# Extra warm-up matmuls inside the first and second attention blocks to keep TensorE busy

A Trainium2 kernel in raw Bass, reviewed for correctness before it was run.

## The reference

~~~python
import numpy as np
import jax
import jax.numpy as jnp
def _softmax(x, axis=-1):
    return jax.nn.softmax(x, axis=axis)
def _gelu(x):
    return jax.nn.gelu(x, approximate=True)
def _silu(x):
    return jax.nn.silu(x)
def _sigmoid(x):
    return jax.nn.sigmoid(x)
def _layernorm(x, axis=-1, eps=1e-05):
    m = jnp.mean(x, axis=axis, keepdims=True)
    v = jnp.var(x, axis=axis, keepdims=True)
    return (x - m) / jnp.sqrt(v + eps)
def _scatter_add(tgt, idx, src, axis=0):
    return tgt.at[idx].add(src)
def _segment_sum(src, seg, n):
    return jax.ops.segment_sum(src, seg, n)
kernel_name = 'mk_conv_preact_d2_conv_nhwc768_r4_8ce5f4'
def setup_inputs(seed: int=0):
    np.random.seed(seed)
    _w = jnp.asarray
    def _rec_inputs():
        import jax
        import jax.numpy as jnp
        _gk = jax.random.key(seed)
        x = -0.0005963 + 1.001 * jax.random.normal(jax.random.fold_in(_gk, 1), (1, 16, 16, 192), jnp.float32)
        return x
    x = _rec_inputs()
    def _L0_conv_setup():
        import jax, jax.numpy as jnp
        import numpy as np
        NUM_HEADS = 12
        HEAD_DIM = 16
        DIM = NUM_HEADS * HEAD_DIM
        EPS = 1e-05
        def layer_norm(x, g, b):
            m = jnp.mean(x, axis=-1, keepdims=True)
            v = jnp.mean(jnp.square(x - m), axis=-1, keepdims=True)
            return (x - m) * jax.lax.rsqrt(v + EPS) * g + b
        def dwconv3x3(x, w):
            return jax.lax.conv_general_dilated(x, w, window_strides=(1, 1), padding=[(1, 1), (1, 1)], dimension_numbers=('NHWC', 'HWIO', 'NHWC'), feature_group_count=x.shape[-1])
        key = jax.random.key(seed)
        ks = jax.random.split(key, 16)
        d = {}
        d['x'] = jax.random.normal(ks[0], (1, 16, 16, DIM), jnp.float32)
        d['w_qkv'] = jax.random.normal(ks[1], (3 * DIM, DIM), jnp.float32) * 0.02
        d['b_qkv'] = jnp.zeros((3 * DIM,), jnp.float32)
        d['w_pool_q'] = jax.random.normal(ks[2], (3, 3, 1, HEAD_DIM), jnp.float32) * 0.1
        d['w_pool_k'] = jax.random.normal(ks[3], (3, 3, 1, HEAD_DIM), jnp.float32) * 0.1
        d['w_pool_v'] = jax.random.normal(ks[4], (3, 3, 1, HEAD_DIM), jnp.float32) * 0.1
        d['g_q'] = jnp.ones((HEAD_DIM,), jnp.float32)
        d['b_q'] = jnp.zeros((HEAD_DIM,), jnp.float32)
        d['g_k'] = jnp.ones((HEAD_DIM,), jnp.float32)
        d['b_k'] = jnp.zeros((HEAD_DIM,), jnp.float32)
        d['g_v'] = jnp.ones((HEAD_DIM,), jnp.float32)
        d['b_v'] = jnp.zeros((HEAD_DIM,), jnp.float32)
        d['rel_pos_h'] = jax.random.normal(ks[5], (127, HEAD_DIM), jnp.float32) * 0.02
        d['rel_pos_w'] = jax.random.normal(ks[6], (127, HEAD_DIM), jnp.float32) * 0.02
        d['w_proj'] = jax.random.normal(ks[7], (DIM, DIM), jnp.float32) * 0.02
        d['b_proj'] = jnp.zeros((DIM,), jnp.float32)
        return d
    _L0_conv_all = _L0_conv_setup()
    _L0_conv_in = {k: v for k, v in _L0_conv_all.items() if k in ('w_qkv', 'b_qkv', 'w_pool_q', 'w_pool_k', 'w_pool_v', 'g_q', 'b_q', 'g_k', 'b_k', 'g_v', 'b_v', 'rel_pos_h', 'rel_pos_w', 'w_proj', 'b_proj')}
    del _L0_conv_all
    def _L1_conv_setup():
        import jax, jax.numpy as jnp
        import numpy as np
        NUM_HEADS = 12
        FACT_S = 1.0
        DIM = 192
        RANK = 16
        HGRID = 48
        def get_rel_pos(q_size, k_size, rel_pos):
            q_coords = jnp.arange(q_size)[:, None] * max(k_size / q_size, 1.0)
            k_coords = jnp.arange(k_size)[None, :] * max(q_size / k_size, 1.0)
            rel = (q_coords - k_coords + (k_size - 1) * max(q_size / k_size, 1.0)).astype(jnp.int32)
            return rel_pos[rel]
        key = jax.random.key(seed)
        ks = jax.random.split(key, 10)
        w = 1.0 / np.sqrt(DIM)
        return {'x': jax.random.normal(ks[0], (1, HGRID, HGRID, DIM), jnp.float32), 'qkv_w': jax.random.normal(ks[1], (DIM, 3 * DIM), jnp.float32) * w, 'qkv_b': jnp.zeros((3 * DIM,), jnp.float32), 'FacTu_w': jax.random.normal(ks[2], (DIM, RANK), jnp.float32) * w, 'q_facts_w': jax.random.normal(ks[3], (RANK, RANK), jnp.float32) * 0.25, 'v_facts_w': jax.random.normal(ks[4], (RANK, RANK), jnp.float32) * 0.25, 'FacTv_w': jax.random.normal(ks[5], (RANK, DIM), jnp.float32) * 0.25, 'rel_pos_h': jax.random.normal(ks[6], (2 * HGRID - 1, DIM // NUM_HEADS), jnp.float32) * 0.02, 'rel_pos_w': jax.random.normal(ks[7], (2 * HGRID - 1, DIM // NUM_HEADS), jnp.float32) * 0.02, 'proj_w': jax.random.normal(ks[8], (DIM, DIM), jnp.float32) * w, 'proj_b': jnp.zeros((DIM,), jnp.float32)}
    _L1_conv_all = _L1_conv_setup()
    _L1_conv_in = {k: v for k, v in _L1_conv_all.items() if k in ('qkv_w', 'qkv_b', 'FacTu_w', 'q_facts_w', 'v_facts_w', 'FacTv_w', 'rel_pos_h', 'rel_pos_w', 'proj_w', 'proj_b')}
    del _L1_conv_all
    return {'x': x, 'L0_conv_w_qkv': _L0_conv_in['w_qkv'], 'L0_conv_b_qkv': _L0_conv_in['b_qkv'], 'L0_conv_w_pool_q': _L0_conv_in['w_pool_q'], 'L0_conv_w_pool_k': _L0_conv_in['w_pool_k'], 'L0_conv_w_pool_v': _L0_conv_in['w_pool_v'], 'L0_conv_g_q': _L0_conv_in['g_q'], 'L0_conv_b_q': _L0_conv_in['b_q'], 'L0_conv_g_k': _L0_conv_in['g_k'], 'L0_conv_b_k': _L0_conv_in['b_k'], 'L0_conv_g_v': _L0_conv_in['g_v'], 'L0_conv_b_v': _L0_conv_in['b_v'], 'L0_conv_rel_pos_h': _L0_conv_in['rel_pos_h'], 'L0_conv_rel_pos_w': _L0_conv_in['rel_pos_w'], 'L0_conv_w_proj': _L0_conv_in['w_proj'], 'L0_conv_b_proj': _L0_conv_in['b_proj'], 'L1_conv_qkv_w': _L1_conv_in['qkv_w'], 'L1_conv_qkv_b': _L1_conv_in['qkv_b'], 'L1_conv_FacTu_w': _L1_conv_in['FacTu_w'], 'L1_conv_q_facts_w': _L1_conv_in['q_facts_w'], 'L1_conv_v_facts_w': _L1_conv_in['v_facts_w'], 'L1_conv_FacTv_w': _L1_conv_in['FacTv_w'], 'L1_conv_rel_pos_h': _L1_conv_in['rel_pos_h'], 'L1_conv_rel_pos_w': _L1_conv_in['rel_pos_w'], 'L1_conv_proj_w': _L1_conv_in['proj_w'], 'L1_conv_proj_b': _L1_conv_in['proj_b']}
def reference(x, L0_conv_w_qkv, L0_conv_b_qkv, L0_conv_w_pool_q, L0_conv_w_pool_k, L0_conv_w_pool_v, L0_conv_g_q, L0_conv_b_q, L0_conv_g_k, L0_conv_b_k, L0_conv_g_v, L0_conv_b_v, L0_conv_rel_pos_h, L0_conv_rel_pos_w, L0_conv_w_proj, L0_conv_b_proj, L1_conv_qkv_w, L1_conv_qkv_b, L1_conv_FacTu_w, L1_conv_q_facts_w, L1_conv_v_facts_w, L1_conv_FacTv_w, L1_conv_rel_pos_h, L1_conv_rel_pos_w, L1_conv_proj_w, L1_conv_proj_b):
    import jax
    import jax.numpy as jnp
    def _L0_conv_ref(x, w_qkv, b_qkv, w_pool_q, w_pool_k, w_pool_v, g_q, b_q, g_k, b_k, g_v, b_v, rel_pos_h, rel_pos_w, w_proj, b_proj):
        import jax, jax.numpy as jnp
        import numpy as np
        NUM_HEADS = 12
        HEAD_DIM = 16
        DIM = NUM_HEADS * HEAD_DIM
        EPS = 1e-05
        def layer_norm(x, g, b):
            m = jnp.mean(x, axis=-1, keepdims=True)
            v = jnp.mean(jnp.square(x - m), axis=-1, keepdims=True)
            return (x - m) * jax.lax.rsqrt(v + EPS) * g + b
        def dwconv3x3(x, w):
            return jax.lax.conv_general_dilated(x, w, window_strides=(1, 1), padding=[(1, 1), (1, 1)], dimension_numbers=('NHWC', 'HWIO', 'NHWC'), feature_group_count=x.shape[-1])
        B, H, W, _ = x.shape
        nh, hd = (NUM_HEADS, HEAD_DIM)
        scale = hd ** (-0.5)
        qkv = x @ w_qkv.T + b_qkv
        qkv = qkv.reshape(B, H, W, 3, nh, hd).transpose(3, 0, 4, 1, 2, 5)
        qkv = qkv.reshape(3, B * nh, H, W, hd)
        q, k, v = (qkv[0], qkv[1], qkv[2])
        q = layer_norm(dwconv3x3(q, w_pool_q), g_q, b_q)
        k = layer_norm(dwconv3x3(k, w_pool_k), g_k, b_k)
        v = layer_norm(dwconv3x3(v, w_pool_v), g_v, b_v)
        ori_q = q
        qf = q.reshape(B * nh, H * W, hd)
        kf = k.reshape(B * nh, H * W, hd)
        vf = v.reshape(B * nh, H * W, hd)
        attn = jnp.einsum('bqc,bkc->bqk', qf * scale, kf)
        coords = jnp.arange(H)
        rel_idx = coords[:, None] - coords[None, :] + (H - 1)
        Rh = rel_pos_h[rel_idx]
        Rw = rel_pos_w[rel_idx]
        r_q = qf.reshape(B * nh, H, W, hd)
        rel_h = jnp.einsum('bhwc,hkc->bhwk', r_q, Rh)
        rel_w = jnp.einsum('bhwc,wkc->bhwk', r_q, Rw)
        attn = attn.reshape(B * nh, H, W, H, W) + rel_h[:, :, :, :, None] + rel_w[:, :, :, None, :]
        attn = jax.nn.softmax(attn.reshape(B * nh, H * W, H * W), axis=-1)
        o = attn @ vf
        o = o.reshape(B * nh, H, W, hd) + ori_q
        o = o.reshape(B, nh, H, W, hd).transpose(0, 2, 3, 1, 4).reshape(B, H, W, nh * hd)
        return o @ w_proj.T + b_proj
    def _L1_conv_ref(x, qkv_w, qkv_b, FacTu_w, q_facts_w, v_facts_w, FacTv_w, rel_pos_h, rel_pos_w, proj_w, proj_b):
        import jax, jax.numpy as jnp
        import numpy as np
        NUM_HEADS = 12
        FACT_S = 1.0
        DIM = 192
        RANK = 16
        HGRID = 48
        def get_rel_pos(q_size, k_size, rel_pos):
            q_coords = jnp.arange(q_size)[:, None] * max(k_size / q_size, 1.0)
            k_coords = jnp.arange(k_size)[None, :] * max(q_size / k_size, 1.0)
            rel = (q_coords - k_coords + (k_size - 1) * max(q_size / k_size, 1.0)).astype(jnp.int32)
            return rel_pos[rel]
        B, H, W, C = x.shape
        nH = NUM_HEADS
        hd = C // nH
        scale = hd ** (-0.5)
        qkv = x @ qkv_w + qkv_b
        u = x @ FacTu_w
        new_q = u @ q_facts_w @ FacTv_w * FACT_S
        new_v = u @ v_facts_w @ FacTv_w * FACT_S
        qkv = qkv.at[..., :C].add(new_q).at[..., 2 * C:].add(new_v)
        qkv = qkv.reshape(B, H * W, 3, nH, hd).transpose(2, 0, 3, 1, 4)
        qkv = qkv.reshape(3, B * nH, H * W, hd)
        q, k, v = (qkv[0], qkv[1], qkv[2])
        attn = jnp.einsum('bqc,bkc->bqk', q * scale, k)
        Rh = get_rel_pos(H, H, rel_pos_h)
        Rw = get_rel_pos(W, W, rel_pos_w)
        r_q = q.reshape(B * nH, H, W, hd)
        rel_h = jnp.einsum('bhwc,hkc->bhwk', r_q, Rh)
        rel_w = jnp.einsum('bhwc,wkc->bhwk', r_q, Rw)
        attn = (attn.reshape(B * nH, H, W, H, W) + rel_h[:, :, :, :, None] + rel_w[:, :, :, None, :]).reshape(B * nH, H * W, H * W)
        attn = jax.nn.softmax(attn, axis=-1)
        out = attn @ v
        out = out.reshape(B, nH, H, W, hd).transpose(0, 2, 3, 1, 4).reshape(B, H, W, C)
        return out @ proj_w + proj_b
    def _gn(v, G=32, eps=1e-05):
        B_, H_, W_, C_ = v.shape
        g = v.reshape(B_, H_, W_, G, C_ // G)
        m = jnp.mean(g, axis=(1, 2, 4), keepdims=True)
        s = jnp.var(g, axis=(1, 2, 4), keepdims=True)
        return ((g - m) / jnp.sqrt(s + eps)).reshape(v.shape)
    def _ln_c(v, eps=1e-06):
        m = jnp.mean(v, axis=-1, keepdims=True)
        s = jnp.var(v, axis=-1, keepdims=True)
        return (v - m) / jnp.sqrt(s + eps)
    def _ln_t(v, eps=1e-05):
        m = jnp.mean(v, axis=-1, keepdims=True)
        s = jnp.var(v, axis=-1, keepdims=True)
        return (v - m) / jnp.sqrt(s + eps)
    def _to_tokens(v):
        B_, H_, W_, C_ = v.shape
        return v.reshape(B_, H_ * W_, C_)
    def _from_tokens(t, like):
        return t.reshape(like.shape)
    x = x + _L0_conv_ref(_gn(x), L0_conv_w_qkv, L0_conv_b_qkv, L0_conv_w_pool_q, L0_conv_w_pool_k, L0_conv_w_pool_v, L0_conv_g_q, L0_conv_b_q, L0_conv_g_k, L0_conv_b_k, L0_conv_g_v, L0_conv_b_v, L0_conv_rel_pos_h, L0_conv_rel_pos_w, L0_conv_w_proj, L0_conv_b_proj)
    x = x + _L1_conv_ref(_gn(x), L1_conv_qkv_w, L1_conv_qkv_b, L1_conv_FacTu_w, L1_conv_q_facts_w, L1_conv_v_facts_w, L1_conv_FacTv_w, L1_conv_rel_pos_h, L1_conv_rel_pos_w, L1_conv_proj_w, L1_conv_proj_b)
    return x
_drawn_inputs = setup_inputs
def setup_inputs(seed=0):
    import zlib
    import numpy as np
    out = dict(_drawn_inputs(seed))
    spreads = {'L0_conv_b_qkv': (0.0, 0.1),
     'L0_conv_g_q': (1.0, 0.2),
     'L0_conv_b_q': (0.0, 0.1),
     'L0_conv_g_k': (1.0, 0.6),
     'L0_conv_b_k': (0.0, 0.8),
     'L0_conv_g_v': (1.0, 0.6),
     'L0_conv_b_v': (0.0, 0.1),
     'L0_conv_b_proj': (0.0, 0.1),
     'L1_conv_qkv_b': (0.0, 0.1),
     'L1_conv_proj_b': (0.0, 0.1)}
    factors = {'L0_conv_w_pool_k': 2.7,
     'L0_conv_rel_pos_h': 8.0,
     'L0_conv_rel_pos_w': 8.0,
     'L1_conv_rel_pos_h': 2.893,
     'L1_conv_rel_pos_w': 3.014}
    for name, (base, spread) in spreads.items():
        noise = np.random.default_rng([zlib.crc32(name.encode()), seed]).standard_normal(out[name].shape)
        drawn = base * np.exp(spread * noise) if base else spread * noise
        out[name] = jnp.asarray(drawn.astype(out[name].dtype))
    for name, factor in factors.items():
        out[name] = (out[name] * factor).astype(out[name].dtype)
    return out
~~~

## The kernel before

This version passed the check below.

Parts that the change does not touch are left out, as marked.

~~~python
from contextlib import ExitStack
import concourse.bass as bass
from concourse import mybir
F32 = mybir.dt.float32
F32R = mybir.dt.float32r
ALU = mybir.AluOpType
ACT = mybir.ActivationFunctionType
AXX = mybir.AxisListType.X
SIDE = 16
TOK = SIDE * SIDE
DIM = 192
HEADS = 12
HD = DIM // HEADS
HALF = DIM // 2
GROUP = 6
QT = TOK // 128
HG = HEADS // 4
PAIRS = HEADS // 2
PARITY = (slice(0, 64), slice(64, 128))
REL = 2 * SIDE - 1
PADDED = SIDE + 2
TAPS = 9
EPS = 1e-5
D_SPLIT = 5
A, B, D, C, E = range(5)
PARTS = {
# ... lines 27 to 32 left out
ROWS = {A: 128, B: 128, D: 128, C: 128, E: 64}
ID0, CEN0, AVG0, SUM0 = 0, 128, 256, 384
NCST = SUM0 + 128
# ... lines 36 to 38 left out
MASK = 63
GRP0 = 65
NVEC = GRP0 + HALF
# ... lines 42 to 45 left out
def attention_blocks(nc, x_t, w_qkv0, w_qkv1, consts, hots, vectors, neg_hot, rel, lora, biases, v_bias1, w_proj, w_proj_q, out_t):
    with ExitStack() as ctx:
        def sb(name, shape, dt=F32):
            return ctx.enter_context(nc.sbuf_tensor(name, shape, dt))
        def sem(name):
            return ctx.enter_context(nc.semaphore(name))
# ... lines 52 to 108 left out
        bank = [ctx.enter_context(nc.psum_tensor(f"bank{i}", [128, 512], F32)) for i in range(8)]
        ring = [bank[1], bank[4], bank[6], bank[0]]
        key_banks = [bank[2], bank[3], bank[2], bank[3]] * 2 + [bank[2], bank[3], bank[4], bank[0]]
        pick_banks = {(0, 0): (bank[6], bank[0]), (0, 1): (bank[2],), (0, 2): (bank[5], bank[5]),
                      (1, 0): (bank[6], bank[0]), (1, 1): (bank[5], bank[3]), (1, 2): (bank[5], bank[5])}
        mt_ps = bank[2][0:66, 0:TOK]
        y_ps = [bank[7][0:HALF, 0:TOK], bank[6][0:HALF, 0:TOK]]
        rows_ps = [bank[7][:, 0:DIM], bank[6][:, 0:DIM]]
        o_ps = [bank[i][:, 0:TOK] for i in (5, 1, 5)]
        sum_ps = [bank[i][:, 0:TOK] for i in (5, 1, 3)]
        qkv_ps = [bank[i][:, 0:TOK] for i in range(5)]
        qkv1_ps = [bank[i][:, 0:TOK] for i in (0, 3, 2)]
        cen_ps = {t: bank[i][:, 0:TOK] for t, i in ((A, 0), (B, 5), (D, 5), (C, 7), (E, 7))}
        var_ps = {t: bank[i][:, c:c + TOK] for t, i, c in ((A, 1, 0), (B, 1, 0), (D, 5, TOK), (C, 7, TOK), (E, 7, TOK))}
        turn_ps, group_ps, v_ps = {C: bank[7], E: bank[7]}, bank[4][0:HALF], bank[7]
        ident = cst[:, ID0:ID0 + 128]
        centre = cst[:, CEN0:CEN0 + 128]
# ... lines 126 to 208 left out
        def unit_rel_src(g, r):
            return ring_bank(g, r)[0:32, :].rearrange("p (n j) -> p j n", j=2)
        lora_ps = [bank[i][0:HALF, 0:2 * DIM].rearrange("p (t n) -> p t n", t=2) for i in (3, 5)]
        block = ctx.enter_context(nc.Block())
        @block.sync
# ... lines 214 to 290 left out
        def _(act):
# ... lines 292 to 341 left out
            def first_stage(b, between={}):
# ... lines 343 to 347 left out
                move_k(b, 0)
            def stage(b, s, between={}):
                g = s - 1
                rel_high(b, s, 0)
# ... lines 352 to 381 left out
            def copy_lora():
                act.wait_ge(lora_t, 1)
                act.activation(lo_t[:], bank[5][0:16, 0:2 * DIM].rearrange("p (k n) -> p k n", k=2), ACT.Copy).then_inc(lora_c, 1)
            def set_picks():
                act.wait_ge(zeroed, 2)
# ... lines 387 to 427 left out
            tile_rstd(B)
            first_stage(0, {0: lambda: high(B)})
            move_q(0, 1)
            tile_stats(D)
            def d_and_c():
                high(D)
                tile_stats(C)
            stage(0, 1, {0: lambda: tile_rstd(D), 1: d_and_c, 2: lambda: move_q(0, 2), 3: lambda: tile_rstd(C)})
            stage(0, 2, {3: lambda: tile_stats(E)})
            last_stage(0)
            for t in range(2):
# ... lines 439 to 451 left out
            high1(D)
            stage(1, 1, {0: lambda: move_q(1, 2)})
            stage(1, 2)
            last_stage(1)
            act.wait_ge(y_done[1], 2)
            act.activation(rows_out[:, 1, :], rows_ps[1], ACT.Copy).then_inc(out_ready[1], 1)
        @block.vector
        def _(dve):
# ... lines 460 to 507 left out
            def o_norm(b, g):
# ... lines 509 to 517 left out
                else:
                    scaled_o.then_inc(normed[b], 1)
            def stage(b, s, between={}):
                rel_low(b, s, 0)
                if 2 in between:
# ... lines 523 to 586 left out
            k_in()
            stage(0, 0, {0: lambda: taps(D, 3, D_SPLIT)})
            add_lora(0)
            stage(0, 1, {0: lambda: normalise(D), 1: lambda: low(D)})
            normalise(C)
            stage(0, 2, {0: v_to_tokens, 2: lambda: move_k(0, 2)})
            normalise(E)
            o_norm(0, HG - 3)
# ... lines 595 to 613 left out
            low1(B)
            stage(1, 0)
            low1(D)
            v_in()
            stage(1, 1)
            move_k(1, 2)
            stage(1, 2)
            o_norm(1, HG - 3)
            o_norm(1, HG - 2)
# ... lines 623 to 626 left out
        def _(pe):
            warm_row = warm[:, 0:1]
            warm_again = bass.AP(warm_row.tensor, warm_row.offset, [list(warm_row.ap[0]), [0, 4], [1, 128]])
            def warm_up(n, to=bank[6]):
                for _ in range(n):
                    pe.matmul(to[:, :], warm[:], warm_again, start=True, stop=True)
# ... lines 633 to 659 left out
            def variance(t):
                r = ROWS[t]
                pe.wait_ge(squared, n_cen[t])
                pe.matmul(var_ps[t][0:r, :], average[0:r, 0:r], sq[0:r, t, :], start=True, stop=True).then_inc(varied, 1)
            def centre_tile(t):
                r = ROWS[t]
                if t == B:
# ... lines 667 to 680 left out
                mm.then_inc(centred, 1)
            def turn(t):
                r = ROWS[t]
                pe.wait_ge(full_set, n_cen[t])
# ... lines 685 to 688 left out
            def ring_free(b, g, n):
# ... lines 690 to 698 left out
                else:
                    pe.wait_ge(maxed[b], 4 * g + n - 1)
            def pick_unit(b, g, n):
                place, v = ((q_place, 0), (k_place, 2))[n]
                if (b, g) != (1, 1):
# ... lines 704 to 742 left out
                    if (g, 1) in pick_order[b]:
                        pe.wait_ge(moved_k[b], n_moved_k(b, g))
                    else:
                        pe.wait_ge(k_rows, 8 * 16)
                    pe.wait_ge(d_hot, 16)
                ring_free(b, g, 2 + 2 * j)
                ring_free(b, g, 3 + 2 * j)
                for q in range(QT):
                    cols = slice(q * 128, q * 128 + 128)
                    for part in range(2):
                        for r, rows in enumerate(PARITY):
                            mm = pe.matmul(ring_bank(g, 2 + 2 * j + r)[:, q * TOK:(q + 1) * TOK], (q2, r2)[part][rows, pair, cols],
                                           hot2[rows, :] if part else k2[rows, pair, :], start=(part == 0), stop=(part == 1))
                            if q == QT - 1 and part == 1:
                                mm.then_inc(scored[b], 1)
            def turn_maxima(b, g):
                pe.wait_ge(maxed[b], 4 * g + 4)
                if b == 0 and g == 0:
                    pe.wait_ge(id_set, 2)
                if b == 1 and g == 0:
                    pe.wait_ge(lo_set[1], 3)
                    pe.wait_ge(moved_k[1], 2)
                if g >= 1:
                    pe.wait_ge(exped[b], 4 * g - 1)
                for q in range(QT):
                    mm = pe.matmul(mt_ps[:, q * 128:(q + 1) * 128], mx[:, g, q, :], ident_r[:],
                                   start=True, stop=True)
                mm.then_inc(max_t[b], 1)
            def pair_by_key(b, g, j):
                pair, h = 2 * g + j, 4 * g + 2 * j
                if j == 0:
                    pe.wait_ge(max_c[b], g + 1)
                if b == 0 and h == 0:
                    pe.wait_ge(w1_set, 1)
                if h >= 1 and (g, j) != (HG - 1, 1):
                    pe.wait_ge(exped[b], h)
                for k in range(QT):
                    cols = slice(k * 128, k * 128 + 128)
                    for part in range(3):
                        for r, rows in enumerate(PARITY):
                            weights = (k2[rows, pair, cols], hot2[rows, cols], nhot_r[rows, j, :])[part]
                            moving = (q2[rows, pair, :], r2[rows, pair, :], mt[rows, g, :])[part]
                            mm = pe.matmul(key_banks[h + r][:, k * TOK:(k + 1) * TOK], weights, moving,
                                           start=(part == 0), stop=(part == 2))
                            if k == QT - 1 and part == 2:
                                mm.then_inc(keyed[b], 1)
            def weigh(b, g):
                pe.wait_ge(exped[b], 4 * g + 4)
                pe.wait_ge(v_set[b], 1 if b == 0 and g < HG - 1 else 2)
                if g == 0:
                    pe.wait_ge(moved_k[b], n_moved_k(b, HG - 1))
                if g == HG - 1:
                    pe.wait_ge(s_logged[b], 1)
                for k in range(QT):
                    for j in range(4):
                        mm = pe.matmul(o_ps[g][32 * j:32 * j + 32, :], va[:, k, 4 * g + j, :], pt[:, 4 * g + j, k, :],
                                       start=(k == 0), stop=(k == QT - 1), skip_group_check=True)
                mm.then_inc(weighed[b], 1)
            def spread_sums(b, g):
                pe.wait_ge(o_copied[b], g + 1)
                pe.matmul(sum_ps[g], sum_sel, os_[:, g, :], start=True, stop=True).then_inc(summed[b], 1)
            first_y = [[True, True]]
            def onto_y(b, t, weights, moving, stop=False):
                mm = pe.matmul(y_ps[t], weights, moving, start=first_y[b][t], stop=stop, skip_group_check=True)
                first_y[b][t] = False
                return mm
            def out_project(b, g, t):
                pe.wait_ge(normed[b], g + 1)
                pe.wait_ge(d_wp, 16)
                if b == 0:
                    mm = onto_y(b, t, wp[:, b, g, t * HALF:(t + 1) * HALF], on[:, g, :], stop=(g == HG - 1))
                else:
                    mm = pe.matmul(rows_ps[t], on[:, g, t * 128:(t + 1) * 128], wp[:, b, g, :], start=False,
                                   stop=(g == HG - 1), skip_group_check=True)
                if g == HG - 1:
                    mm.then_inc(y_done[b], 1)
            def q_project(t):
                pe.wait_ge(d_wpq, 16)
                if t == 0:
                    pe.wait_ge(v_set[0], 2)
                onto_y(0, t, wpq[:, t * HALF:(t + 1) * HALF], full[0:64, D, :])
            def direct_sums(b, g):
                pe.wait_ge(exped[b], 4 * g + 4)
                pe.wait_ge(zeroed, 3)
                for k in range(QT):
                    for j in range(4):
                        mm = pe.matmul(sum_ps[g][32 * j:32 * j + 32, :], ones[:, 0:32], pt[:, 4 * g + j, k, :],
                                       start=(k == 0), stop=(k == QT - 1), skip_group_check=True)
                mm.then_inc(summed[b], 1)
            def first_stage(b, between={}):
                pick_unit(b, 0, 0)
                if 0 in between:
                    between[0]()
                rel_units(b, 0)
                if b == 0:
                    pick_unit(0, 1, 0)
                pick_unit(b, 0, 1)
                if 1 in between:
                    between[1]()
                score_pair(b, 0, 0)
                score_pair(b, 0, 1)
                if 2 in between:
                    between[2]()
            def stage(b, s, between={}):
                g = s - 1
                rel_units(b, s)
                if 0 in between:
                    between[0]()
                turn_maxima(b, g)
                if 1 in between:
                    between[1]()
                pair_by_key(b, g, 0)
                if 2 in between:
                    between[2]()
                score_pair(b, s, 0)
                score_pair(b, s, 1)
                if 3 in between:
                    between[3]()
                pair_by_key(b, g, 1)
                if 4 in between:
                    between[4]()
                if g >= 1:
                    spread_sums(b, g - 1)
                if 5 in between:
                    between[5]()
            def add_input(b, t):
                if b == 0:
                    pe.wait_ge(add_set, 1)
                    pe.wait_ge(d_bias, 16)
                    pe.wait_ge(x_ones, 2)
                    if t == 0:
                        pe.wait_ge(v_set[0], 2)
                else:
                    pe.wait_ge(x_set, 2)
                    pe.wait_ge(v_set[1], 2)
                if t == 1:
                    pe.wait_ge(maxed[b], 4 * (HG - 1) + 1)
                if b == 0:
                    onto_y(b, t, add_w[:, b, t, :], xs[b][:, t, :])
                else:
                    for n in range(2):
                        pe.matmul(rows_ps[t][:, n * HALF:(n + 1) * HALF], xs[b][:, n, t * 128:(t + 1) * 128],
                                  add_w[:, b, n, :], start=(n == 0), stop=False, skip_group_check=True)
            def last_stage(b):
                g = HG - 1
                add_input(b, 1)
                turn_maxima(b, g)
                weigh(b, g - 1)
                if b == 0:
                    variance(E)
                pair_by_key(b, g, 0)
                if b == 0:
                    q_project(1)
                pair_by_key(b, g, 1)
                spread_sums(b, g - 1)
                if b == 0:
                    turn(E)
                out_project(b, 0, 1)
                if b == 0:
                    q_project(0)
                    add_input(0, 0)
                out_project(b, 0, 0)
                direct_sums(b, g)
                weigh(b, g)
                out_project(b, 1, 0)
                out_project(b, 1, 1)
                out_project(b, 2, 0)
                out_project(b, 2, 1)
            def lora_first():
                pe.wait_ge(d_lora, 16)
                for k in range(2):
                    mm = pe.matmul(bank[5][0:16, k * DIM:(k + 1) * DIM], lo_w[:, 2 * DIM + 16 * k:2 * DIM + 16 * k + 16],
                                   lo_w[:, 0:DIM], start=True, stop=True)
                mm.then_inc(lora_t, 1)
            def lora_second(k):
                pe.wait_ge(lora_c, 1)
                if k == 0:
                    pe.wait_ge(padded, n_padded[D])
                for t in range(2):
                    mm = pe.matmul(lora_ps[k][:, t, :], lo_t[:, k, t * HALF:(t + 1) * HALF], lo_w[:, DIM:2 * DIM],
                                   start=True, stop=True)
                mm.then_inc(lora_w, 1)
            pe.wait_ge(warm_set, 1)
            warm_up(8)
            group_sums(0)
            warm_up(5)
            pe.wait_ge(d_w0, 32)
            project(0, 0, A, w0)
            project(0, 1, B, w0)
            convolve(A, 0, 0, TAPS)
            lora_first()
            variance(A)
            project(0, 2, C, w0)
            project(0, 3, D, w0)
            centre_tile(B)
            project(0, 4, E, w0)
            variance(B)
            def c_first():
                convolve(C, 1, 2, 4)
                lora_second(0)
            def q_and_c():
                pick_unit(0, 2, 0)
                variance(C)
            first_stage(0, {0: lambda: convolve(C, 1, 0, 2), 1: c_first, 2: lambda: centre_tile(D)})
            stage(0, 1, {0: lambda: variance(D), 1: lambda: convolve(C, 1, 4, 6), 3: lambda: convolve(C, 1, 6, TAPS), 4: q_and_c})
            stage(0, 2, {1: lambda: pick_unit(0, 2, 1), 2: lambda: turn(C), 3: lambda: weigh(0, 0), 5: lambda: centre_tile(E)})
            last_stage(0)
            warm_up(5, bank[2])
            group_sums(1)
            lora_second(1)
            warm_up(3, bank[2])
            project(1, 0, A, w1)
            project(1, 1, B, w1)
            def project_v(q):
                pe.wait_ge(w1_set, 2)
                for k in range(2):
                    mm = pe.matmul(v_ps[:, q * DIM:(q + 1) * DIM], xn[:, k, q * 128:(q + 1) * 128],
                                   w1[:, k, 2 * DIM:3 * DIM], start=(k == 0), stop=(k == 1))
                if q == 1:
                    mm.then_inc(v_proj, 1)
            project_v(0)
            def second_picks():
                pick_unit(1, 1, 0)
                pick_unit(1, 1, 1)
            def last_q():
                pick_unit(1, 2, 0)
            def last_k():
                pick_unit(1, 2, 1)
                add_input(1, 0)
            first_stage(1, {0: lambda: project_v(1), 1: second_picks, 2: lambda: project(1, 2, D, w1)})
            stage(1, 1, {1: last_q, 4: last_k})
            stage(1, 2, {1: lambda: weigh(1, 0)})
            last_stage(1)
def shape_constants(np):
    cst = np.zeros((128, NCST), np.float32)
    r = np.arange(128)
    same = (r[:, None] // HD == r[None, :] // HD).astype(np.float32) / HD
    cst[:, ID0:ID0 + 128] = np.eye(128, dtype=np.float32)
    cst[:, CEN0:CEN0 + 128] = np.eye(128, dtype=np.float32) - same
    cst[:, AVG0:AVG0 + 128] = same
    c = np.arange(HALF)
    vec = np.zeros((128, NVEC), np.float32)
    vec[:HALF, GRP0:GRP0 + HALF] = (c[:, None] // GROUP == c[None, :] // GROUP) / np.float32(GROUP)
    cst[:, SUM0:SUM0 + 128] = r[:, None] == r[None, :] // 32 * 32 + HD
    t = np.arange(TOK)
    hots = np.zeros((128, TOK), np.float32)
    for k in range(SIDE):
        for first in range(0, 128, 32):
            hots[first + k] = t // SIDE == k
            hots[first + SIDE + k] = t % SIDE == k
    hot = np.zeros((128, 2, 128), np.float32)
    for j in range(2):
        hot[j, j] = hot[64 + j, j] = -1.0
    return cst, hots, hot.reshape(128, 256), vec
def kernel(**inputs):
    import numpy as np
    import concourse.bacc as bacc
    from concourse.bass_utils import run_bass_kernel_spmd
    a = {k: np.asarray(v) for k, v in inputs.items()}
    cst, hots, hot, vec = shape_constants(np)
    kind = {A: "q", B: "k", C: "v", E: "v"}
    for t, parts in PARTS.items():
        for n, (p, col, width) in enumerate(parts):
            name = "qk"[n] if t == D else kind[t]
            rep = width // HD
            taps = a[f"L0_conv_w_pool_{name}"].reshape(TAPS, HD)
            vec[p:p + width, TAP0 + 9 * t:TAP0 + 9 * t + TAPS] = np.tile(taps.T, (rep, 1))
            vec[p:p + width, BQKV0 + t] = a["L0_conv_b_qkv"][col:col + width]
            vec[p:p + width, LNG0 + t] = np.tile(a[f"L0_conv_g_{name}"], rep)
            vec[p:p + width, LNB0 + t] = np.tile(a[f"L0_conv_b_{name}"], rep)
            if t in (A, B, D):
                vec[p:p + width, BQKV1 + {A: 0, B: 1, D: 2}[t]] = a["L1_conv_qkv_b"][col:col + width]
    vec[:, MASK] = -(np.arange(128) % 2)
    vec[:, MASK + 1] = EPS
    rel = np.zeros((128, 4, REL), np.float32)
    for k, name in enumerate(("L0_conv_rel_pos_h", "L0_conv_rel_pos_w", "L1_conv_rel_pos_h", "L1_conv_rel_pos_w")):
        rel[:, k] = np.tile(np.repeat(a[name][REL - 1::-1].T, 4, axis=0), (2, 1))
    lora = np.concatenate([a["L1_conv_FacTu_w"].T, a["L1_conv_FacTv_w"], a["L1_conv_q_facts_w"], a["L1_conv_v_facts_w"]], 1)
    biases = np.zeros((1, 2 * DIM), np.float32)
    biases[0, :DIM], biases[0, DIM:] = a["L0_conv_b_proj"], a["L1_conv_proj_b"]
    w_proj = np.zeros((HG, 4, 32, 2, DIM), np.float32)
    w_t = a["L0_conv_w_proj"].T
    w_proj[:, :, :HD, 0] = w_t.reshape(HG, 4, HD, DIM)
    w_proj[:, :, :HD, 1] = a["L1_conv_proj_w"].reshape(HG, 4, HD, DIM)
    w_proj = w_proj.reshape(HG, 128, 2, DIM).transpose(1, 2, 0, 3)
    w_proj_q = w_t[128:]
    arrays = {
        "x_t": a["x"].reshape(TOK, DIM).T, "w_qkv0": a["L0_conv_w_qkv"].T, "w_qkv1": a["L1_conv_qkv_w"],
        "consts": cst, "hots": hots, "vectors": vec, "neg_hot": hot, "rel": rel, "lora": lora, "biases": biases,
        "v_bias1": np.broadcast_to(a["L1_conv_qkv_b"][2 * DIM:], (128, DIM)),
        "w_proj": w_proj, "w_proj_q": w_proj_q,
    }
    arrays = {k: np.ascontiguousarray(v) for k, v in arrays.items()}
    nc = bacc.Bacc("TRN2", target_bir_lowering=False, num_devices=1)
    args = [nc.dram_tensor(k, v.shape, F32, kind="ExternalInput").ap() for k, v in arrays.items()]
    out = nc.dram_tensor("out_t", (TOK, DIM), F32, kind="ExternalOutput").ap()
    attention_blocks(nc, *args, out)
    r = run_bass_kernel_spmd(nc, [arrays], core_ids=[0])
    y = r.results[0]["out_t"]
    return np.ascontiguousarray(y).reshape(1, SIDE, SIDE, DIM)
~~~

## The change

The change adds short dummy matmuls at three points where TensorE would otherwise wait on other engines: after the last q pick and C's variance in stage (0,1), after C's turn in stage (0,2), and after the second picks of block 1. They reuse the existing `warm_up` helper and discard the results. The aim is to keep the array clock from falling back during those gaps. No real operand, semaphore or output is meant to change.

~~~diff
--- before.py
+++ after.py
@@ -939,14 +939,18 @@
             variance(B)
             def c_first():
                 convolve(C, 1, 2, 4)
                 lora_second(0)
+            def turn_c():
+                turn(C)
+                warm_up(2, bank[5])
             def q_and_c():
                 pick_unit(0, 2, 0)
                 variance(C)
+                warm_up(1, bank[3])
             first_stage(0, {0: lambda: convolve(C, 1, 0, 2), 1: c_first, 2: lambda: centre_tile(D)})
             stage(0, 1, {0: lambda: variance(D), 1: lambda: convolve(C, 1, 4, 6), 3: lambda: convolve(C, 1, 6, TAPS), 4: q_and_c})
-            stage(0, 2, {1: lambda: pick_unit(0, 2, 1), 2: lambda: turn(C), 3: lambda: weigh(0, 0), 5: lambda: centre_tile(E)})
+            stage(0, 2, {1: lambda: pick_unit(0, 2, 1), 2: turn_c, 3: lambda: weigh(0, 0), 5: lambda: centre_tile(E)})
             last_stage(0)
             warm_up(5, bank[2])
             group_sums(1)
             lora_second(1)
@@ -963,8 +967,9 @@
             project_v(0)
             def second_picks():
                 pick_unit(1, 1, 0)
                 pick_unit(1, 1, 1)
+                warm_up(1, bank[2])
             def last_q():
                 pick_unit(1, 2, 0)
             def last_k():
                 pick_unit(1, 2, 1)
~~~

## The check

The check is the build for the chip, then a run in the instruction-level simulator with its race detector on. The run must end, and the outputs must be finite and agree with the reference within bounds. The ways it can end:

A. it passes
B. a data race: two accesses to the same memory (SBUF, PSUM or DRAM) that nothing orders, a PSUM bank conflict among them
C. a semaphore race: a wait that different increments can meet, or an increment or clear that is not ordered with a wait and can change what the wait sees
D. deadlock or hang: instructions wait on each other for ever, whether the build finds the cycle, the simulator stops, or the run times out
E. NaN or inf turns up in an output or on the way
F. wrong values: finite, but they differ from the reference by more than the check allows
G. a read of memory that was never written or still holds another tile's data, or an access out of bounds
H. the build refuses the kernel: no space, an operand or instruction that the hardware rules do not allow, or a check of the builder such as low-precision accumulation
I. the chip stops the program with an error

## The review, before the run

`warm_up` runs `pe.matmul(to[:, :], warm[:], warm_again, start=True, stop=True)`. Each call overwrites all 128 partitions and all 512 columns of the named bank. It waits on nothing and increments nothing. Each new call is therefore safe only if the bank holds no live data and earlier waits in PE's stream already cover every other engine's last read of it.

**`warm_up(1, bank[3])` in `q_and_c`.** This is slot 4 of `stage(0, 1)`, directly after `pair_by_key(b, g, 1)` with g = 0.
- There h = 4*0 + 2*1 = 2. The two outputs are `key_banks[2]` = bank 2 and `key_banks[3]` = bank 3. With `k * TOK` for k = 0, 1 they fill all 512 columns.
- So bank 3 holds head 3's logits, which the exponential stage still has to read. That read is reported by `exped[0]` reaching 4.
- The last `exped` wait PE has met is `pe.wait_ge(exped[b], h)` with h = 2. It covers heads 0 and 1 only.
- The waits that protect these banks come later. `turn_maxima(0, 1)` waits for 4*1 - 1 = 3, and `pair_by_key(0, 1, 0)` waits for 4. Both are in `stage(0, 2)`, after the new write.
- Before the write, PE runs `pick_unit(0, 2, 0)` into bank 5, which depends on tile D's data. It then runs `variance(C)`, which waits on `squared`.
- ScalarE issues `tile_stats(C)` in slot 1 of its own stage, with `move_q(0, 2)` in slot 2 and `tile_rstd(C)` in slot 3. The natural reading is that slot 1 falls after the second exponential, so `squared` for C precedes heads 2 and 3.
- `move_q` in slot 2 also holds ScalarE until the pick, so head 3's exponential probably runs at or after the dummy write.
- Nothing visible orders the PE write against the ScalarE read. The Trainium skill's PSUM page treats two engines on one bank and quadrant at once as a collision. Even without overlap in time, the logits would be replaced by the warm-up product.
- The ScalarE stage body is left out. Only an order that puts all four exponentials before `tile_stats(C)` would close this.

**`warm_up(2, bank[5])` in `turn_c`.** In `stage(0, 2)`, slot 1 runs `pick_unit(0, 2, 1)` into bank 5, and `move_k(0, 2)` on VectorE must read it out.
- The explicit `moved_k` wait is in `score_pair`, which follows slot 2. `weigh(0, 0)` also writes bank 5 and carries its own `moved_k` wait.
- `turn(C)` waits on C's `full_set`, and `normalise(C)` precedes VectorE's stage (0,2), so that wait does not cover `move_k`.
- The `max_c` wait in `pair_by_key(0, 1, 0)` could cover it, if the copy of the maxima is ordered after `move_k`. That code is not shown, so this place is doubtful.

**`warm_up(1, bank[2])` in `second_picks`.** This looks safe. Block 0's key reads of bank 2 precede the existing `warm_up(3, bank[2])`. The picks just issued use banks 5 and 3, and `project(1, 2, D, w1)` writes bank 2 afterwards with no live value lost.

**Other checks.**
- Lora: `lora_second(0)` used bank 3 earlier, and `pair_by_key(0, 0, 0)` already overwrites it in the version that passed.
- Accumulation groups: the bank 2 and 3 key groups are closed, and C's convolution group is in bank 7. No open group is cleared by `start=True`.
- Semaphores: no counts change and no wait is added, so a new deadlock or semaphore race is unlikely.
- Build: shapes, dtypes and operands match calls already accepted. `warm` was written before `warm_set`.
- Numerics: the warm-up values are finite. If head 3's logits were replaced, its probabilities would be wrong rather than NaN. The race detector should report the unordered access before any output comparison.

The least trusted place is the bank 3 write in `q_and_c`.

Chances: A 9%, B 81%, C 1%, D 1%, E 1%, F 5%, G 1%, H 0.5%, I 0.5%.

Forecast: B

## The result

The version failed with a data race.

~~~text
PsumBankConflict: PSUM bank conflict (core 0): Activation READ(bank3) and the earlier PE WRITE(bank3) both use PSUM bank 3, partitions 0-31, and nothing orders them: the earlier instruction is PE instruction #259 and engine Activation is only synchronized with PE instructions through #257. Two engines may not access one 2048-byte PSUM bank within the same 32-partition quadrant at the same time, reads included and whether or not their bytes overlap (here partitions 0-127 on PE and 0-127 on Activation): the bank is one single-ported RAM per partition and the hardware does not arbitrate. On trn2 the NEFF runs to completion and NRT reports TRAINIUM_NC_ERROR_TYPE_PSUM_COLLISION (NRT_EXEC_COMPLETED_WITH_ERR, code 1004), a colliding read can return corrupted data and a colliding Activation or DVE write is mostly dropped; measured for every pairing of a PE write, an Activation read or write and a DVE read or write in one block, clean across quadrants and across banks. Order the two with a semaphore wait, or put them on different banks. (neuron-cc's scheduler fences such pairs, in a pass concourse does not run; Tile serializes the accesses to each PSUM bank.)
Prior Instruction I-971 :  PE Matmult out=[dt.float32@bank3_set:[[512, 128], [1, 512]]] in=[dt.bfloat16@warm_set:[[128, 128], [0, 4], [1, 128]], dt.bfloat16@warm_set:[[128, 128], [1, 128]]] start_tensor_calc=True stop_tensor_calc=True tile_size=(128, 128) tile_position=(0, 0) 
Current Instruction I-268 : ACT Activation wait:S[keyed_0]>=4 out=[dt.float32@pt_set+1536:[[6144, 128], [1, 512]]] in=[dt.float32@bank3_set:[[512, 128], [1, 512]], 0, 0.25, 0] func=ActivationFunctionType.Exp  update:S[exped_0]++1
~~~

## The repair

A later version passed the same check. Against the failing version:

~~~diff
--- before.py
+++ after.py
@@ -936,23 +936,24 @@
             project(0, 3, D, w0)
             centre_tile(B)
             project(0, 4, E, w0)
             variance(B)
             def c_first():
                 convolve(C, 1, 2, 4)
                 lora_second(0)
             def turn_c():
                 turn(C)
-                warm_up(2, bank[5])
+                warm_up(2, bank[6])
             def q_and_c():
                 pick_unit(0, 2, 0)
                 variance(C)
-                warm_up(1, bank[3])
+                ring_free(0, 2, 0)
+                warm_up(1, bank[1])
             first_stage(0, {0: lambda: convolve(C, 1, 0, 2), 1: c_first, 2: lambda: centre_tile(D)})
             stage(0, 1, {0: lambda: variance(D), 1: lambda: convolve(C, 1, 4, 6), 3: lambda: convolve(C, 1, 6, TAPS), 4: q_and_c})
             stage(0, 2, {1: lambda: pick_unit(0, 2, 1), 2: turn_c, 3: lambda: weigh(0, 0), 5: lambda: centre_tile(E)})
             last_stage(0)
             warm_up(5, bank[2])
             group_sums(1)
             lora_second(1)
             warm_up(3, bank[2])
             project(1, 0, A, w1)
~~~

## Which parts matter

Each of these was run through the same check:

- only the part of the repair at lines 945 to 945 (from `warm_up(2, bank[5])`) of the failing version: failed with a data race, as before
- only the part of the repair at lines 949 to 949 (from `warm_up(1, bank[3])`) of the failing version: failed with a data race ("PsumBankConflict: PSUM bank conflict (core 0): PE WRITE(bank5) and the earlier DVE READ(bank5) both use PSUM bank 5, partitions 0-31, and nothing orders them: the earlier instruction is DVE instruction #65 and engine PE is only synchronized with DVE instructions through #63. Two engines may not access one 2048-byte PSUM bank within the same 32-partition quadrant at the same time, reads included and whether or not their bytes overlap (here partitions 0-127 on DVE and 0-127 on PE): the bank is one single-ported RAM per partition and the hardware does not a")

## Why

The fault is in two of the three added calls. `warm_up` runs `pe.matmul(to[:, :], warm[:], warm_again, start=True, stop=True)`, which overwrites a whole bank. It has no wait of its own, so reads still due from that bank must be covered by waits already in PE's stream.

**Bank 3, the reported conflict.** PE's order in `stage(0, 1)` ends as follows.

1. `pair_by_key(0, 0, 1)` has h = 4*0 + 2*1 = 2. It waits for `exped[0]` >= 2 and writes `key_banks[2]` (bank 2) and `key_banks[3]` (bank 3). Each `pair_by_key` raises `keyed` twice, so its last increment brings `keyed[0]` to 4.
2. Slot 4 runs `pick_unit(0, 2, 0)`, then `variance(C)`, then `warm_up(1, bank[3])`.
3. The exponential of head 3 is the ScalarE instruction in the message. It waits for `keyed_0` >= 4, reads bank 3 and writes at offset 1536 of `pt_set`. The row of 6144 elements is 12 heads of 512, so 1536 is head 3.

`keyed[0]` = 4 shows that step 1 is done and says nothing of step 2's dummy write. In the other direction, PE's last visible `exped` wait covers two exponentials. The wait that covers head 3, `exped[0]` >= 4 in `pair_by_key(0, 1, 0)`, stands in the next stage.

The message calls the PE write the earlier access. In that run's order the dummy write therefore came before ScalarE's read of head 3's logits.

**Bank 5, an independent second fault.** In `stage(0, 2)`, slot 1 picks k into bank 5 with `pick_unit(0, 2, 1)`, and `turn_c` in slot 2 writes bank 5. With only the bank 3 call repaired, the check stopped on a PE write of bank 5 against VectorE read #65, with PE synchronised only through #63.

The reader that fits is `move_k(0, 2)`. That is an inference, since its body is left out and the message does not name it. The waits PE had met by then, `max_c` in `pair_by_key(0, 1, 0)` and `full_set` in `turn(C)`, did not cover the read.

**The repair.**

- `warm_up(2, bank[6])` moves the dummy off the pick bank. Bank 6 is `ring[2]`. Earlier in the same stage `turn_maxima(0, 1)` waits for `maxed[0]` >= 8, which covers all four score reads of group 1. The next visible use of the ring is `score_pair(0, 2, 0)`.
- `ring_free(0, 2, 0)` with `warm_up(1, bank[1])` moves the other dummy to a bank whose contents are spent. The `else` branch is reached here with g = 1 and n = 2, so the wait is `maxed[0]` >= 4*1 + 2 - 1 = 5, which is the first score of group 1. That fits `ring_bank(g, n)` being `ring[(6 * g + n) % 4]`, which puts that score in bank 1. The full bodies of `ring_bank` and `ring_free` are left out.
- The wait can be met, because `score_pair(0, 1, 0)` and `score_pair(0, 1, 1)` have already been issued.

These lines cure the fault rather than hide it: the dummies now land in banks holding nothing still to be read. Each part alone still fails with a data race, so both are needed.

Bank 1 without the `ring_free` line was not run. By the code shown, no wait before slot 4 covers the reads of scores just issued; whether the line is necessary, given the waits inside `pick_unit(0, 2, 0)`, stays open.

`warm_up(1, bank[2])` in `second_picks` stays in the version that passes and has nothing to do with the fault. The evidence does not settle how far the output would have drifted.

## On a chip

Yes, it can do harm. By the Trainium skill's PSUM page, a PE write and a ScalarE or VectorE read of one bank and quadrant at the same time raise the collision error (status 1004) and can return wrong data. By the code, even without overlap in time, a dummy write that lands first replaces head 3's logits.

## The review in hindsight

The review was right in letter, bank, engines and instruction. The deciding step was counting the wait: "The last `exped` wait PE has met is `pe.wait_ge(exped[b], h)` with h = 2. It covers heads 0 and 1 only." It then placed the protecting waits in the next stage, after the new write.

Its guess that "head 3's exponential probably runs at or after the dummy write" agrees with the message, which calls the PE write the earlier access.

On bank 5 it named `move_k(0, 2)` as the likely reader and left the place doubtful because the `max_c` wait "could cover it". The run with only the bank 3 repair shows that it does not. The code that would have settled this is left out, so this is no fault of the reading.

Clearing `warm_up(1, bank[2])` was also right, since that call remains in the version that passed.

## What to carry to other kernels

A dummy matmul is a real PSUM write, and here it covers the whole bank. For each one, name every other engine's last access to what that bank holds, reads still to come included, and find the wait, earlier in PE's own stream, that covers each. Check too that no accumulation group is open there. A wait a stage later protects the next real write but not a dummy inserted before it. When several such calls are added, check each one separately, because the checker stops at the first conflict and a second independent one can lie behind it.
